# Rework of the last row group's tail: the final adjacency tiles split into pieces, and the closing combine, normalise and store done in two halves

A Trainium2 kernel in raw Bass, reviewed for correctness before it was run.

## The reference

~~~python
import numpy as np
import jax
import jax.numpy as jnp
def _softmax(x, axis=-1):
    return jax.nn.softmax(x, axis=axis)
def _gelu(x):
    return jax.nn.gelu(x, approximate=True)
def _silu(x):
    return jax.nn.silu(x)
def _sigmoid(x):
    return jax.nn.sigmoid(x)
def _layernorm(x, axis=-1, eps=1e-05):
    m = jnp.mean(x, axis=axis, keepdims=True)
    v = jnp.var(x, axis=axis, keepdims=True)
    return (x - m) / jnp.sqrt(v + eps)
def _scatter_add(tgt, idx, src, axis=0):
    return tgt.at[idx].add(src)
def _segment_sum(src, seg, n):
    return jax.ops.segment_sum(src, seg, n)
kernel_name = 'mk_adj_resnorm_d1_adj_r2_dd10dc'
def setup_inputs(seed: int=0):
    np.random.seed(seed)
    _w = jnp.asarray
    def _rec_inputs():
        import jax
        import jax.numpy as jnp
        _gk = jax.random.key(seed)
        x = -0.0005207 + 1.001 * jax.random.normal(jax.random.fold_in(_gk, 1), (8192, 128), jnp.float32)
        _w = (1.0 + jnp.arange(8192, dtype=jnp.float32)) ** (-0.5)
        _w = _w / _w.mean()
        _pij = jnp.clip(0.00195312 * _w[:, None] * _w[None, :], 0.0, 1.0)
        _a = jax.random.uniform(jax.random.fold_in(_gk, 2), (8192, 8192)) < _pij
        _a = jnp.logical_or(_a, jnp.eye(8192, dtype=bool))
        _af = _a.astype(jnp.float32)
        _af = _af * jax.random.uniform(jax.random.fold_in(_gk, 3), (8192, 8192), jnp.float32, 0.05, 1)
        adj = _af
        return (x, adj)
    x, adj = _rec_inputs()
    def _L0_gnn_setup():
        import jax, jax.numpy as jnp
        import numpy as np
        ALPHA = 0.1
        N, F = (8192, 128)
        key = jax.random.key(seed)
        k1, k2, k3 = jax.random.split(key, 3)
        x = jax.random.normal(k1, (N, F), dtype=jnp.float32)
        adj = jax.random.uniform(k2, (N, N), dtype=jnp.float32)
        h = jax.random.normal(k3, (N, F), dtype=jnp.float32)
        return {'x': x, 'adj': adj, 'h': h}
    _L0_gnn_all = _L0_gnn_setup()
    _L0_gnn_in = {k: v for k, v in _L0_gnn_all.items() if k in ('h',)}
    del _L0_gnn_all
    return {'x': x, 'adj': adj, 'L0_gnn_h': _L0_gnn_in['h']}
def reference(x, adj, L0_gnn_h):
    import jax
    import jax.numpy as jnp
    def _L0_gnn_ref(x, adj, h):
        import jax, jax.numpy as jnp
        import numpy as np
        ALPHA = 0.1
        N, F = (8192, 128)
        return (1.0 - ALPHA) * (adj @ x) + ALPHA * h
    x = _layernorm(x + _L0_gnn_ref(x, adj, L0_gnn_h), axis=-1)
    return x
_drawn_inputs = setup_inputs
def setup_inputs(seed=0):
    import zlib
    import numpy as np
    out = dict(_drawn_inputs(seed))
    spreads = {}
    factors = {}
    for name, (base, spread) in spreads.items():
        noise = np.random.default_rng([zlib.crc32(name.encode()), seed]).standard_normal(out[name].shape)
        drawn = base * np.exp(spread * noise) if base else spread * noise
        out[name] = jnp.asarray(drawn.astype(out[name].dtype))
    for name, factor in factors.items():
        out[name] = (out[name] * factor).astype(out[name].dtype)
    return out
~~~

## The kernel before

This version passed the check below.

~~~python
from contextlib import ExitStack
import numpy as np
import concourse.bass as bass
from concourse import mybir
from concourse.alu_op_type import AluOpType as ALU
P = 128
N = 8192
F = 128
C = 4
W = C * P
G = N // W
TILE = C * W
TILES = G
HALF = TILES // 2
X_TILES = N // P * F // TILE
LEAD_IN = [("x", 0), *(("adj", s) for s in range(4)), ("x", 1), *(("adj", s) for s in range(4, HALF)),
           ("x", 2), ("x", 3)]
RAW, HEADS, RESTS = 8, 4, 4
ALPHA = 0.1
EPS = 1e-5
def build(nc, x, adj, h, out):
    fp32, fp32r = mybir.dt.float32, mybir.dt.float32r
    ACT = mybir.ActivationFunctionType
    with ExitStack() as ctx:
        def sbuf(name, shape, dtype=fp32):
            return ctx.enter_context(nc.sbuf_tensor(name, shape, dtype))
        def psum(name):
            return ctx.enter_context(nc.psum_tensor(name, [P, W], fp32))
        def sem(name):
            return ctx.enter_context(nc.semaphore(name))
        raw = sbuf("raw", [P, RAW, TILE])
        head = sbuf("head", [P, HEADS, TILE], fp32r)
        rest = sbuf("rest", [P, RESTS, TILE], fp32r)
        x_head = sbuf("x_head", [P, X_TILES * TILE], fp32r)
        x_rest = sbuf("x_rest", [P, X_TILES * TILE], fp32r)
        identity = sbuf("identity", [P, P])
        h_in = sbuf("h_in", [P, W])
        x_rows = sbuf("x_rows", [P, W])
        residual = sbuf("residual", [P, W])
        first_sum = sbuf("first_sum", [P, W])
        y_t = sbuf("y_t", [P, W])
        z = sbuf("z", [P, C, F])
        normed = sbuf("normed", [P, C, F])
        stats = sbuf("stats", [P, C, 6])
        mean_var = sbuf("mean_var", [P, C, 2])
        eps = sbuf("eps", [P, 1])
        std = sbuf("std", [P, C])
        rstd = sbuf("rstd", [P, C])
        acc = [psum("acc_first"), psum("acc_second")]
        turned = psum("turned")
        raw_landed = [sem(f"raw_landed_{i}") for i in range(RAW)]
        head_ready = sem("head_ready")
        rest_ready = sem("rest_ready")
        tile_used = sem("tile_used")
        first_saved = sem("first_saved")
        y_t_ready = sem("y_t_ready")
        turned_ready = sem("turned_ready")
        h_landed = sem("h_landed")
        h_scaled = sem("h_scaled")
        x_rows_ready = sem("x_rows_ready")
        residual_ready = sem("residual_ready")
        z_ready = sem("z_ready")
        stats_ready = sem("stats_ready")
        var_ready = sem("var_ready")
        std_ready = sem("std_ready")
        rstd_ready = sem("rstd_ready")
        normed_ready = sem("normed_ready")
        normed_free = sem("normed_free")
        zeroed = sem("zeroed")
        identity_ready = sem("identity_ready")
        eps_ready = sem("eps_ready")
        block = ctx.enter_context(nc.Block())
        def slot(s):
            return (s + X_TILES) % RAW
        def landings(g, s):
            return 16 * (TILES // RAW * g + (s + X_TILES) // RAW + 1)
        @block.sync
        def _(sp):
            def load(g, s):
                sp.wait_ge(rest_ready, TILES * g + (s + X_TILES - RAW + 1))
                sp.dma_start(raw[:, slot(s), :], adj[TILES * g + s]).then_inc(raw_landed[slot(s)], 16)
            for q, (what, i) in enumerate(LEAD_IN):
                if q >= RAW:
                    sp.wait_ge(rest_ready, q - RAW + 1)
                source = x[:, i * TILE:(i + 1) * TILE] if what == "x" else adj[i]
                sp.dma_start(raw[:, q % RAW, :], source).then_inc(raw_landed[q % RAW], 16)
            sp.dma_start(h_in[:, :], h[0]).then_inc(h_landed, 16)
            with sp.Fori(0, G - 1) as g:
                for s in range(HALF, HALF + TILES):
                    load(g, s)
                    if s == TILES:
                        sp.wait_ge(h_scaled, g + 1)
                        sp.dma_start(h_in[:, :], h[g + 1]).then_inc(h_landed, 16)
            for s in range(HALF, TILES):
                load(G - 1, s)
        @block.gpsimd
        def _(pool):
            nc.gpsimd.memset(eps[:, :], EPS).then_inc(eps_ready, 1)
            nc.gpsimd.memset(identity[:, :], 0.0).then_inc(zeroed, 1)
            pool.wait_ge(zeroed, 1)
            nc.gpsimd.affine_select(out=identity[:, :], in_=identity[:, :], compare_op=ALU.not_equal,
                                    fill=1.0, base=0, pattern=[[-1, P]],
                                    channel_multiplier=1).then_inc(identity_ready, 1)
            def make_residual(g):
                pool.wait_ge(h_landed, 16 * g + 16)
                nc.gpsimd.tensor_tensor(x_rows[:, :], x_head[:, bass.ds(g * W, W)].bitcast(fp32),
                                        x_rest[:, bass.ds(g * W, W)].bitcast(fp32),
                                        ALU.add).then_inc(x_rows_ready, 1)
                nc.gpsimd.tensor_scalar(residual[:, :], h_in[:, :], ALPHA, None,
                                        ALU.mult).then_inc(h_scaled, 1)
                pool.wait_ge(h_scaled, g + 1)
                pool.wait_ge(x_rows_ready, g + 1)
                nc.gpsimd.tensor_tensor(residual[:, :], residual[:, :], x_rows[:, :],
                                        ALU.add).then_inc(residual_ready, 1)
            pool.wait_ge(head_ready, len(LEAD_IN))
            pool.wait_ge(rest_ready, len(LEAD_IN))
            make_residual(0)
            with pool.Fori(1, G) as g:
                pool.wait_ge(z_ready, g)
                make_residual(g)
        @block.scalar
        def _(act):
            def make_head(g, s):
                act.wait_ge(raw_landed[slot(s)], landings(g, s))
                act.wait_ge(tile_used, TILES * g + (s - HEADS + 1))
                nc.scalar.copy(head[:, s % HEADS, :], raw[:, slot(s), :]).then_inc(head_ready, 1)
            def save_first(g):
                act.wait_ge(tile_used, TILES * g + HALF)
                nc.scalar.copy(first_sum[:, :], acc[0][:, :]).then_inc(first_saved, 1)
            def make_std(g):
                act.wait_ge(var_ready, g + 1)
                nc.scalar.activation(std[:, :], mean_var[:, :, 1], ACT.Sqrt,
                                     bias=eps[:, :]).then_inc(std_ready, 1)
            def store(g):
                act.wait_ge(normed_ready, g + 1)
                act.dma_start(out[g], normed[:, :, :]).then_inc(normed_free, 16)
            act.sem_inc(normed_free, 16)
            for q, (what, i) in enumerate(LEAD_IN):
                act.wait_ge(raw_landed[q % RAW], 16 * (q // RAW + 1))
                if what == "x":
                    target = x_head[:, i * TILE:(i + 1) * TILE]
                else:
                    target = head[:, i % HEADS, :]
                    if i >= HEADS:
                        act.wait_ge(tile_used, i - HEADS + 1)
                nc.scalar.copy(target, raw[:, q % RAW, :]).then_inc(head_ready, 1)
            act.wait_ge(eps_ready, 1)
            with act.Fori(0, G - 1) as g:
                for s in range(HALF, HALF + TILES):
                    if s == HALF + 3:
                        save_first(g)
                    if s == TILES + 6:
                        make_std(g)
                    make_head(g, s)
                store(g)
            for s in range(HALF, TILES):
                if s == HALF + 3:
                    save_first(G - 1)
                make_head(G - 1, s)
            make_std(G - 1)
            store(G - 1)
            act.wait_ge(normed_free, 16 * G + 16)
        @block.vector
        def _(dve):
            def make_rest(g, s):
                dve.wait_ge(raw_landed[slot(s)], landings(g, s))
                dve.wait_ge(head_ready, TILES * g + (X_TILES + s + 1))
                dve.wait_ge(tile_used, TILES * g + (s - RESTS + 1))
                nc.vector.tensor_tensor(rest[:, s % RESTS, :], raw[:, slot(s), :],
                                        head[:, s % HEADS, :].bitcast(fp32),
                                        ALU.subtract).then_inc(rest_ready, 1)
            def make_y_t(g):
                dve.wait_ge(tile_used, TILES * g + TILES)
                dve.wait_ge(first_saved, g + 1)
                nc.vector.tensor_tensor(y_t[:, :], acc[1][:, :], first_sum[:, :],
                                        ALU.add).then_inc(y_t_ready, 1)
            def make_z(g):
                dve.wait_ge(turned_ready, g + 1)
                dve.wait_ge(residual_ready, g + 1)
                nc.vector.scalar_tensor_tensor(out=z[:, :, :].rearrange("p c f -> p (c f)"),
                                               in0=turned[:, :], scalar=1.0 - ALPHA,
                                               in1=residual[:, :], op0=ALU.mult,
                                               op1=ALU.add).then_inc(z_ready, 1)
            def make_stats(g):
                dve.wait_ge(z_ready, g + 1)
                for c in range(C):
                    nc.vector.bn_stats(stats[:, c, :], z[:, c, :]).then_inc(stats_ready, 1)
            def make_var(g):
                for c in range(C):
                    last = nc.vector.bn_aggr(mean_var[:, c, :], stats[:, c, :])
                last.then_inc(var_ready, 1)
            def make_normed(g):
                dve.wait_ge(std_ready, g + 1)
                nc.vector.reciprocal(rstd[:, :], std[:, :]).then_inc(rstd_ready, 1)
                dve.wait_ge(rstd_ready, g + 1)
                dve.wait_ge(normed_free, 16 * g + 16)
                for c in range(C):
                    last = nc.vector.tensor_scalar(normed[:, c, :], z[:, c, :], mean_var[:, c, 0:1],
                                                   rstd[:, c:c + 1], ALU.subtract, ALU.mult)
                last.then_inc(normed_ready, 1)
            for q, (what, i) in enumerate(LEAD_IN):
                dve.wait_ge(raw_landed[q % RAW], 16 * (q // RAW + 1))
                dve.wait_ge(head_ready, q + 1)
                if what == "x":
                    part = slice(i * TILE, (i + 1) * TILE)
                    target, its_head = x_rest[:, part], x_head[:, part]
                else:
                    target, its_head = rest[:, i % RESTS, :], head[:, i % HEADS, :]
                    if i >= RESTS:
                        dve.wait_ge(tile_used, i - RESTS + 1)
                nc.vector.tensor_tensor(target, raw[:, q % RAW, :], its_head.bitcast(fp32),
                                        ALU.subtract).then_inc(rest_ready, 1)
            with dve.Fori(0, G - 1) as g:
                for s in range(HALF, HALF + TILES):
                    if s == TILES + 1:
                        make_y_t(g)
                    if s == TILES + 3:
                        make_z(g)
                    if s == TILES + 4:
                        make_stats(g)
                        dve.wait_ge(stats_ready, C * g + C)
                    if s == TILES + 6:
                        make_normed(g)
                    make_rest(g, s)
                    if s == TILES + 4:
                        make_var(g)
            for s in range(HALF, TILES):
                make_rest(G - 1, s)
            make_y_t(G - 1)
            make_z(G - 1)
            make_stats(G - 1)
            dve.wait_ge(stats_ready, C * G)
            make_var(G - 1)
            make_normed(G - 1)
        @block.tensor
        def _(pe):
            def multiply(g, s, ready):
                bank = acc[s // HALF % 2]
                place = s % HALF
                blocks = [slice(j * F, (j + 1) * F) for j in range(C * (s % TILES), C * (s % TILES) + C)]
                pe.wait_ge(head_ready, ready)
                for j, k in enumerate(blocks):
                    moving = head[:, s % HEADS, j * W:(j + 1) * W]
                    nc.tensor.matmul(bank[:, :], x_head[:, k], moving,
                                     start=(place == 0 and j == 0), stop=False)
                    nc.tensor.matmul(bank[:, :], x_rest[:, k], moving, start=False, stop=False)
                pe.wait_ge(rest_ready, ready)
                for j, k in enumerate(blocks):
                    last = nc.tensor.matmul(bank[:, :], x_head[:, k], rest[:, s % RESTS, j * W:(j + 1) * W],
                                            start=False, stop=(place == HALF - 1 and j == C - 1))
                last.then_inc(tile_used, 1)
            def turn(g):
                pe.wait_ge(y_t_ready, g + 1)
                for c in range(C):
                    last = nc.tensor.transpose(turned[:, c * P:(c + 1) * P], y_t[:, c * P:(c + 1) * P],
                                               identity[:, :])
                last.then_inc(turned_ready, 1)
            pe.wait_ge(identity_ready, 1)
            for q, (what, i) in enumerate(LEAD_IN):
                if what == "x":
                    pe.wait_ge(head_ready, q + 1)
                    pe.wait_ge(rest_ready, q + 1)
                else:
                    multiply(0, i, q + 1)
            with pe.Fori(0, G - 1) as g:
                for s in range(HALF, HALF + TILES):
                    if s == TILES:
                        pe.wait_ge(first_saved, g + 1)
                    if s == TILES + 2:
                        turn(g)
                    multiply(g, s, TILES * g + (X_TILES + s + 1))
            for s in range(HALF, TILES):
                multiply(G - 1, s, TILES * (G - 1) + X_TILES + s + 1)
            turn(G - 1)
def kernel(x, adj, L0_gnn_h):
    import concourse.bacc as bacc
    from concourse.bass_utils import run_bass_kernel_spmd
    x, adj, h = (np.asarray(a) for a in (x, adj, L0_gnn_h))
    arrays = {
        "x": np.ascontiguousarray(x.reshape(G, P, C * F).transpose(1, 0, 2).reshape(P, -1)),
        "adj": np.ascontiguousarray(
            adj.reshape(G, P, C, G, P, C).transpose(0, 3, 4, 5, 2, 1).reshape(G * TILES, P, TILE)),
        "h": np.ascontiguousarray(h.reshape(G, P, C * F)),
    }
    nc = bacc.Bacc("TRN2", target_bir_lowering=False, num_devices=1)
    fp32 = mybir.dt.float32
    args = [nc.dram_tensor(name, a.shape, fp32, kind="ExternalInput").ap() for name, a in arrays.items()]
    out = nc.dram_tensor("out", (G, P, C * F), fp32, kind="ExternalOutput").ap()
    build(nc, *args, out)
    result = run_bass_kernel_spmd(nc, [arrays], core_ids=[0]).results[0]["out"]
    return result.reshape(N, F)
~~~

## The change

The change shortens the serial tail after the last adjacency tile lands. The last three tiles are loaded, split into head and rest, and multiplied in two, two and four pieces, so each engine starts as soon as a piece arrives. The first half-sum of the last row group is transposed and added to the residual early. Only the second half-sum is left for the end, where it passes through transpose, combine, statistics, normalisation and store in two column halves that overlap across engines.

~~~diff
--- before.py
+++ after.py
@@ -15,8 +15,11 @@
 X_TILES = N // P * F // TILE
 LEAD_IN = [("x", 0), *(("adj", s) for s in range(4)), ("x", 1), *(("adj", s) for s in range(4, HALF)),
            ("x", 2), ("x", 3)]
 RAW, HEADS, RESTS = 8, 4, 4
+WHOLE = TILES - 3
+PIECES = [(s, j, C // n) for s, n in zip(range(WHOLE, TILES), (2, 2, 4)) for j in range(0, C, C // n)]
+SPLITS = TILES * (G - 1) + X_TILES + WHOLE
 ALPHA = 0.1
 EPS = 1e-5
 def build(nc, x, adj, h, out):
     fp32, fp32r = mybir.dt.float32, mybir.dt.float32r
@@ -47,9 +50,11 @@
         std = sbuf("std", [P, C])
         rstd = sbuf("rstd", [P, C])
         acc = [psum("acc_first"), psum("acc_second")]
         turned = psum("turned")
+        last_turned = [psum(f"last_turned_{i}") for i in range(2)]
         raw_landed = [sem(f"raw_landed_{i}") for i in range(RAW)]
+        piece_landed = [sem(f"piece_landed_{i}") for i in range(len(PIECES))]
         head_ready = sem("head_ready")
         rest_ready = sem("rest_ready")
         tile_used = sem("tile_used")
         first_saved = sem("first_saved")
@@ -65,8 +70,11 @@
         std_ready = sem("std_ready")
         rstd_ready = sem("rstd_ready")
         normed_ready = sem("normed_ready")
         normed_free = sem("normed_free")
+        last_y_ready = sem("last_y_ready")
+        last_turned_ready = sem("last_turned_ready")
+        last_z_ready = sem("last_z_ready")
         zeroed = sem("zeroed")
         identity_ready = sem("identity_ready")
         eps_ready = sem("eps_ready")
         block = ctx.enter_context(nc.Block())
@@ -90,10 +98,20 @@
                     load(g, s)
                     if s == TILES:
                         sp.wait_ge(h_scaled, g + 1)
                         sp.dma_start(h_in[:, :], h[g + 1]).then_inc(h_landed, 16)
-            for s in range(HALF, TILES):
+            for s in range(HALF, WHOLE):
                 load(G - 1, s)
+            for n, (s, j, blocks) in enumerate(PIECES):
+                part = slice(j * W, (j + blocks) * W)
+                sp.wait_ge(rest_ready, TILES * (G - 1) + s + X_TILES - RAW + 1)
+                sp.dma_start(raw[:, slot(s), part], adj[TILES * (G - 1) + s][:, part]).then_inc(piece_landed[n], 16)
+            for part in range(2):
+                sp.wait_ge(normed_ready, G + part)
+                blocks = slice(part * C // 2, (part + 1) * C // 2)
+                sp.dma_start(out[G - 1][:, part * W // 2:(part + 1) * W // 2],
+                             normed[:, blocks, :]).then_inc(normed_free, 16)
+            sp.wait_ge(normed_free, 16 * (G + 2))
         @block.gpsimd
         def _(pool):
             nc.gpsimd.memset(eps[:, :], EPS).then_inc(eps_ready, 1)
             nc.gpsimd.memset(identity[:, :], 0.0).then_inc(zeroed, 1)
@@ -152,15 +170,26 @@
                     if s == TILES + 6:
                         make_std(g)
                     make_head(g, s)
                 store(g)
-            for s in range(HALF, TILES):
+            for s in range(HALF, WHOLE):
                 if s == HALF + 3:
                     save_first(G - 1)
                 make_head(G - 1, s)
-            make_std(G - 1)
-            store(G - 1)
-            act.wait_ge(normed_free, 16 * G + 16)
+            for n, (s, j, blocks) in enumerate(PIECES):
+                part = slice(j * W, (j + blocks) * W)
+                act.wait_ge(piece_landed[n], 16)
+                act.wait_ge(tile_used, TILES * (G - 1) + s - HEADS + 1)
+                nc.scalar.copy(head[:, s % HEADS, part], raw[:, slot(s), part]).then_inc(head_ready, 1)
+            act.wait_ge(tile_used, TILES * G)
+            for part in range(2):
+                cols = slice(part * W // 2, (part + 1) * W // 2)
+                nc.scalar.copy(y_t[:, cols], acc[1][:, cols]).then_inc(last_y_ready, 1)
+            for part in range(2):
+                cols = slice(part * C // 2, (part + 1) * C // 2)
+                act.wait_ge(var_ready, G + part)
+                nc.scalar.activation(std[:, cols], mean_var[:, cols, 1], ACT.Sqrt,
+                                     bias=eps[:, :]).then_inc(std_ready, 1)
         @block.vector
         def _(dve):
             def make_rest(g, s):
                 dve.wait_ge(raw_landed[slot(s)], landings(g, s))
@@ -223,16 +252,46 @@
                         make_normed(g)
                     make_rest(g, s)
                     if s == TILES + 4:
                         make_var(g)
-            for s in range(HALF, TILES):
+            for s in range(HALF, WHOLE):
                 make_rest(G - 1, s)
-            make_y_t(G - 1)
-            make_z(G - 1)
-            make_stats(G - 1)
-            dve.wait_ge(stats_ready, C * G)
-            make_var(G - 1)
-            make_normed(G - 1)
+                if s == WHOLE - 1:
+                    make_z(G - 1)
+            for n, (s, j, blocks) in enumerate(PIECES):
+                part = slice(j * W, (j + blocks) * W)
+                dve.wait_ge(piece_landed[n], 16)
+                dve.wait_ge(head_ready, SPLITS + n + 1)
+                dve.wait_ge(tile_used, TILES * (G - 1) + s - RESTS + 1)
+                nc.vector.tensor_tensor(rest[:, s % RESTS, part], raw[:, slot(s), part],
+                                        head[:, s % HEADS, part].bitcast(fp32),
+                                        ALU.subtract).then_inc(rest_ready, 1)
+            for part in range(2):
+                blocks = range(part * C // 2, (part + 1) * C // 2)
+                z_part = z[:, blocks.start:blocks.stop, :].rearrange("p c f -> p (c f)")
+                dve.wait_ge(last_turned_ready, part + 1)
+                dve.wait_ge(z_ready, G)
+                nc.vector.scalar_tensor_tensor(out=z_part, in0=last_turned[part][:, 0:W // 2],
+                                               scalar=1.0 - ALPHA, in1=z_part, op0=ALU.mult,
+                                               op1=ALU.add).then_inc(last_z_ready, 1)
+                dve.wait_ge(last_z_ready, part + 1)
+                for c in blocks:
+                    nc.vector.bn_stats(stats[:, c, :], z[:, c, :]).then_inc(stats_ready, 1)
+                for c in blocks:
+                    dve.wait_ge(stats_ready, C * (G - 1) + c + 1)
+                    last = nc.vector.bn_aggr(mean_var[:, c, :], stats[:, c, :])
+                last.then_inc(var_ready, 1)
+            dve.wait_ge(normed_free, 16 * G)
+            for part in range(2):
+                blocks = range(part * C // 2, (part + 1) * C // 2)
+                dve.wait_ge(std_ready, G + part)
+                nc.vector.reciprocal(rstd[:, blocks.start:blocks.stop],
+                                     std[:, blocks.start:blocks.stop]).then_inc(rstd_ready, 1)
+                dve.wait_ge(rstd_ready, G + part)
+                for c in blocks:
+                    last = nc.vector.tensor_scalar(normed[:, c, :], z[:, c, :], mean_var[:, c, 0:1],
+                                                   rstd[:, c:c + 1], ALU.subtract, ALU.mult)
+                last.then_inc(normed_ready, 1)
         @block.tensor
         def _(pe):
             def multiply(g, s, ready):
                 bank = acc[s // HALF % 2]
@@ -268,11 +327,36 @@
                         pe.wait_ge(first_saved, g + 1)
                     if s == TILES + 2:
                         turn(g)
                     multiply(g, s, TILES * g + (X_TILES + s + 1))
-            for s in range(HALF, TILES):
+            for s in range(HALF, WHOLE):
                 multiply(G - 1, s, TILES * (G - 1) + X_TILES + s + 1)
-            turn(G - 1)
+            pe.wait_ge(first_saved, G)
+            for c in range(C):
+                last = nc.tensor.transpose(turned[:, c * P:(c + 1) * P], first_sum[:, c * P:(c + 1) * P],
+                                           identity[:, :])
+            last.then_inc(turned_ready, 1)
+            for n, (s, first, blocks) in enumerate(PIECES):
+                pe.wait_ge(head_ready, SPLITS + n + 1)
+                for j in range(first, first + blocks):
+                    k = slice((C * s + j) * F, (C * s + j + 1) * F)
+                    moving = head[:, s % HEADS, j * W:(j + 1) * W]
+                    nc.tensor.matmul(acc[1][:, :], x_head[:, k], moving, start=False, stop=False)
+                    nc.tensor.matmul(acc[1][:, :], x_rest[:, k], moving, start=False, stop=False)
+                pe.wait_ge(rest_ready, SPLITS + n + 1)
+                for j in range(first, first + blocks):
+                    k = slice((C * s + j) * F, (C * s + j + 1) * F)
+                    last = nc.tensor.matmul(acc[1][:, :], x_head[:, k], rest[:, s % RESTS, j * W:(j + 1) * W],
+                                            start=False, stop=(n == len(PIECES) - 1))
+                if first + blocks == C:
+                    last.then_inc(tile_used, 1)
+            for part in range(2):
+                pe.wait_ge(last_y_ready, part + 1)
+                for c in range(C // 2):
+                    at = part * W // 2 + c * P
+                    last = nc.tensor.transpose(last_turned[part][:, c * P:(c + 1) * P],
+                                               y_t[:, at:at + P], identity[:, :])
+                last.then_inc(last_turned_ready, 1)
 def kernel(x, adj, L0_gnn_h):
     import concourse.bacc as bacc
     from concourse.bass_utils import run_bass_kernel_spmd
     x, adj, h = (np.asarray(a) for a in (x, adj, L0_gnn_h))
~~~

## The check

The check is the build for the chip, then a run in the instruction-level simulator with its race detector on. The run must end, and the outputs must be finite and agree with the reference within bounds. The ways it can end:

A. it passes
B. a data race: two accesses to the same memory (SBUF, PSUM or DRAM) that nothing orders, a PSUM bank conflict among them
C. a semaphore race: a wait that different increments can meet, or an increment or clear that is not ordered with a wait and can change what the wait sees
D. deadlock or hang: instructions wait on each other for ever, whether the build finds the cycle, the simulator stops, or the run times out
E. NaN or inf turns up in an output or on the way
F. wrong values: finite, but they differ from the reference by more than the check allows
G. a read of memory that was never written or still holds another tile's data, or an access out of bounds
H. the build refuses the kernel: no space, an operand or instruction that the hardware rules do not allow, or a check of the builder such as low-precision accumulation
I. the chip stops the program with an error

## The review, before the run

Constants: G=16, TILES=16, HALF=8, X_TILES=4 and WHOLE=13. PIECES has eight entries: (13,0,2), (13,2,2), (14,0,2), (14,2,2) and four single blocks of tile 15. SPLITS is 257.

**head_ready / rest_ready.** The lead-in gives 12, the loop 240, and tiles 8..12 give 5, so 257 = SPLITS. Each piece adds one on ACT and one on DVE. PE and DVE wait for `SPLITS + n + 1`, which only piece n can complete, because each semaphore has one in-order incrementer.

**raw slots.** Pieces wait for `rest_ready` 250, 251 and 252 for s=13, 14, 15. The slots' previous tenants have load indices 249, 250 and 251, so those counts release exactly them. ACT had already read them, because every rest waits for its head. Each piece has its own `piece_landed[n]`, so two transfers into one slot cannot fill each other's count.

**head and rest slots.** The waits on `tile_used` are 250, 251 and 252, and tiles 249..251 are the previous users. `tile_used` rises only when `first + blocks == C`, once per tile, and ends at 256 = `TILES * G`. No piece waits on another piece's `tile_used`.

**acc[1].** The group starts at s=8 in `multiply`, and all pieces use `start=False`. The indices `C * s + j` run 52..63 and match the old block list. ACT reads the bank only after `tile_used` reaches 256, and PE then writes only `last_turned`.

**turned and first_sum.** PE overwrites `turned` after `first_saved` 16 and after tile 252, whose rest DVE made after `make_z(14)` had read the bank. ACT alone writes `first_sum`, and nothing overwrites it after `save_first(15)`.

**Deadlock.** `make_z(15)` follows `make_rest(15, 12)` on DVE. It needs PE's transposes, which need only tile 252 and `first_saved`; ACT's save needs `tile_used` 248. It also needs `residual_ready` 16, which rests on `z_ready` 15 and the sixteenth h load, both earlier. No cycle.

**y_t.** ACT now writes it. Its last reader, `turn(14)`, precedes the matmul that brings `tile_used` to 256. PE reads each half after `last_y_ready` and ACT writes the other half, so the columns are disjoint.

**PSUM banks.** There are five of eight. Each `last_turned` half has its own bank, so DVE reads bank 0 while PE fills bank 1 without sharing. ACT reading `acc[1]` meets no PE write.

**z.** `make_z(15)` comes after `make_normed(14)` on the same engine, and its wait for `turned_ready` 16 orders the two: PE's transposes follow its wait for `rest_ready` 257, which DVE raised after `make_normed(14)`. The in-place update waits for `z_ready` 16, and `bn_stats` waits for `last_z_ready`. Its inputs are one PSUM and one SBUF operand.

**Statistics.** `stats_ready` waits are 61..64 after 60 from the loop. `var_ready`, `std_ready` and `rstd_ready` go 15→16→17, matching `G + part`. ACT reads `mean_var[:, 0:2, 1]` while DVE may write blocks 2 and 3, which are disjoint bytes.

**normed and normed_free.** The initial 16 plus 15 stores gives 256, the value DVE waits for. The two SP stores come only after DVE has passed that wait, through `normed_ready` 16 and 17. They share `normed_free`, but the only later wait is for 288, which needs both in full. The store of half 0 reads columns DVE is not writing.

**Numerics and layout.** 0.9·T(first) + residual + 0.9·T(second) equals the old expression up to fp32 rounding. Every transposed column that DVE reads has been written. The [P,256] output slice and the [P,2,128] source agree in order and element count, as the old [P,512] and [P,4,128] pair did.

**Space.** No SBUF is added, and there are about forty semaphores.

The place that deserves the least trust is the pair of final stores. They are in flight together, write row-interleaved halves of `out[G - 1]`, and share one semaphore. Their elements are disjoint and the wait takes the full total, so only an analysis using bounding ranges would object.

A 0.90, B 0.03, C 0.02, D 0.01, E 0.005, F 0.015, G 0.005, H 0.01, I 0.005

Forecast: A

## The result

The version passed the check.

## Which parts matter

Each of these was run through the same check:

- the change without its part at lines 160 to 162 (from `make_std(G - 1)`) of the kernel before: deadlocked ("DeadlockException: Deadlock detected! / simulate(): machine quiescent with 41 timeline(s) still parked — deadlock: /   core 0 I-1229: parked on DeviceAcquire { device: Engine { engine: PE, component: WAIT_STAGE }, role: OTHER, parts: DeviceParts { mask: 65535, mode: 0 } }")
- the change without its part at lines 227 to 274 (from `for s in range(HALF, TILES):`) of the kernel before: failed with a data race ("RaceCondition: Single-core race (core 0) / READ(head) without proper synchronization with prior op WRITE(head) which is Activation instruction #305, but this READ is only synchronized with Activation instructions through #304. / Prior Instruction I-464 : ACT TensorCopy wait:S[tile_used]>=250 out=[dt.float32r@head_set+3072:[[8192, 128], [1, 1024]]] in=[dt.float32@raw_set+3072:[[16384, 128], [1, 1024]]]  update:S[head_ready]++1")

## Why

The tail holds because each piece carries its own exact count, and every buffer it reuses is released by a count reached earlier.

**Piece counts.** `head_ready` and `rest_ready` stand at 12 + 240 + 5 = 257 = `SPLITS` after tile 12 of the last group. PE and DVE wait for `SPLITS + n + 1`, so the head of piece n is released by ACT's copy n and its rest, on PE, by DVE's subtraction n. A per-tile count would cover only the first piece of tile 13.

The run with the DVE and PE tails put back shows exactly this. `multiply(G - 1, 13, ...)` waits for `head_ready` 258, which piece 0 meets, and then reads all four blocks of head slot 1. The reported write is `head_set+3072` with 1024 elements. Slot 1 starts at 2048, so this is blocks 2 and 3, which is piece 1. DVE cannot be the reader: its `raw_landed` wait for slot 1 is 528, while only 512 is ever posted there.

**Who supplies the pieces.** In the run without the ACT part, `make_std(G - 1)` comes directly after ACT's tiles 8 to 12 and waits for `var_ready` 16. On DVE the piece loop comes before the sixteenth increment of `var_ready`, and its piece 0 waits for `head_ready` 258. ACT has no piece copies left, so the count stays at 257. ACT waits for DVE, DVE waits for ACT, and PE waits for the same 258. The message names an instruction parked on acquiring PE's wait stage but no semaphore; the cycle is read from the code.

**Slots.** `raw` reuse waits for `rest_ready` 250, 251 and 252, which are the rests of the previous tenants. `head` and `rest` reuse waits for the same values of `tile_used`, and PE reaches 253 with tile 12. `piece_landed[n]` keeps several transfers into one raw slot apart.

**acc[1].** `if first + blocks == C` raises `tile_used` once per tile, so 256 means that the whole sum is finished. With an increment for every piece the count would reach 256 at piece 2, and ACT could copy an unfinished bank (not run).

**turned and z.** PE overwrites `turned` only after `rest_ready` 257, and DVE produced that rest after `make_z(14)`. `make_z(G - 1)` waits for `residual_ready` 16 and for PE's transposes, which need `first_saved` 16 and the matmuls up to tile 12, so it does not wait on pieces. The in-place update of `z` waits for `z_ready` 16, and `bn_stats` waits for `last_z_ready`.

**Halves.** Each `last_turned` half has its own bank, so DVE reads one while PE writes the other. `y_t`, `std`, `mean_var` and `normed` are split into disjoint columns.

**Final stores.** DVE overwrites `normed` after `normed_free` 256, which is the first 16 plus 15 stores. The two SP stores start only after `normed_ready` 16 and 17. They share the semaphore, but the one later wait is for 288, which needs both in full.

The evidence does not settle whether each single wait is needed, since only two large parts were left out. It does not show how much time is saved. The SP part and the declarations were not run on their own.

## On a chip

The pass does not measure whether the shorter tail is faster on a chip, nor the chip's rounding in the fp32r head and rest split; nothing shown covers either. `ACT.Sqrt` is also open: the Trainium skill's page "ScalarE: Activation LUTs" gives its table a loose accuracy budget and advises checking the error. The bank separation that avoids a PSUM collision rests on the code.

## The review in hindsight

The forecast was right. The deciding step was the count "257 = SPLITS" with one in-order incrementer per semaphore, followed by "only piece n can complete" the wait. Both left-out runs fail at that seam: one when ACT no longer supplies counts 258 to 265, the other when PE reads a whole tile on count 258.

The deadlock paragraph took `make_z(15)` as the risky wait and closed it with `first_saved`, `tile_used` 248 and `residual_ready` 16, which stands.

The place given least trust, the two final stores on one semaphore, passed as the review worked it out: disjoint elements and a wait for the full 288. The seam that the runs show to be breakable was the piece count, which the review closed first but did not single out. No real flaw in its arithmetic appears.

## What to carry to other kernels

When a tile is split into pieces, recount every wait that used to mean "the tile is ready". A reader that still waits per tile can be released by an early piece's count and read columns whose write it has not waited for, as the race above shows. Change producer and consumers together, because a consumer waiting for piece counts that nobody posts deadlocks. Where two DMAs in flight share a semaphore, check that every later wait on it is for the full total: the Trainium skill's page "DMA: Bandwidth & Descriptors" says that a smaller count can be filled by one transfer's early completions before the other has fully landed.
